# A change to a kernel

A Trainium2 kernel in raw Bass. Each change is traced through the code before it is run; then its result is given, and at the end why.

## The inputs

From the reference program:

~~~python
kernel_name = 'mk_seq_postln_d1_jaxref_r8_1f3d50'
~~~

The reference program's inputs, by name, type and shape:

~~~text
L0_attn_x: float32 [1, 2048, 128]
L0_attn_Wq: float32 [128, 1024]
L0_attn_Wk: float32 [128, 1024]
L0_attn_Wv: float32 [128, 256]
L0_attn_Wa: float32 [128, 8]
L0_attn_Wb: float32 [128, 8]
L0_attn_Wg: float32 [128, 256]
L0_attn_Wo: float32 [256, 128]
L0_attn_A_log: float32 [8]
L0_attn_dt_bias: float32 [8]
L0_attn_conv_q: float32 [1024, 4]
L0_attn_conv_k: float32 [1024, 4]
L0_attn_conv_v: float32 [256, 4]
L0_attn_o_norm_w: float32 [32]
L0_ffn_k0: bool [256, 512]
L0_ffn_k1: bool [512, 512]
L0_ffn_k2: bool [512, 128]
L0_ffn_s0: float32 []
L0_ffn_s1: float32 []
L0_ffn_s2: float32 []
~~~

## The kernel

This version passes the check below. Parts that the changes do not touch are left out, as marked.

~~~python
from contextlib import ExitStack
import concourse.bass as bass
from concourse import mybir
F32 = mybir.dt.float32
F16 = mybir.dt.float16
U8 = mybir.dt.uint8
ALU = mybir.AluOpType
ACT = mybir.ActivationFunctionType
AX = mybir.AxisListType
P = 128
C = 64
B = 32
GT = 512
TPG = GT // P
CPG = GT // C
TAPS = 4
EPS = 1e-5
NEG = -1e30
LN2 = 0.6931471805599453
def order(groups, heads, pairs):
    def prepare(s):
        out = []
        for m in range(pairs):
            if m < pairs - 1:
                out.append(("proj", s, m))
            if m >= 1:
                out.append(("silu", s, m - 1))
            if m >= 2:
                out.append(("norm2", s, m - 2))
        out += [("norm2", s, pairs - 2), ("proj", s, pairs - 1), ("silu", s, pairs - 1)]
        out += [("gate", s, jj) for jj in range(TPG // 2)]
        out.append(("logs", s, 0))
        out += [("vals", s, jj) for jj in range(TPG // 2)]
        for j in range(TPG):
            out.append(("decay", s, j))
            for hh in range(2):
                out.append(("scores", s, 2 * j + hh))
        out.append(("units", s, 0))
        for t in range(1, B):
            out.append(("invert", s, t))
        out.append(("blocks", s, 0))
        for j in range(TPG):
            out.append(("turn", s, j))
            out.append(("cross1", s, j))
            out.append(("cross2", s, j))
        return out
    def recur(s):
        out = []
        tail = finish(s)
        for c in range(CPG):
            if c % 2 == 0:
                out += [("keys", s, c // 2 * 2), ("keys", s, c // 2 * 2 + 1)]
            out += [("read", s, c), ("solve", s, c), ("state", s, c), ("outs", s, c)]
            if c % 2:
                out += tail[c // 2 * 6:c // 2 * 6 + 6]
        return out
    def finish(s):
        out = []
        for j in range(TPG):
            out += [("rms", s, j), ("mix", s, j), ("ln1", s, j), ("up", s, j), ("mid", s, j), ("down", s, j)]
        return out
    steps = []
    for s in range(groups):
        steps += prepare(s) + recur(s)
    return steps
def post_ln_block(nc, x, Wq, Wk, Wv, Wa, Wb, Wg, Wo, A_log, dt_bias, conv_q, conv_k, conv_v, o_norm_w,
                  k0, k1, k2, s0, s1, s2, out):
    T, D = x.shape
    H = A_log.shape[0]
    VD = Wv.shape[1] // H
    HV = H * VD
    F = k1.shape[0]
    assert D == P and Wq.shape[1] == H * P and HV == 2 * P and F == 4 * P and T % GT == 0
    NT = T // P
    NG = T // GT
    NP = H + 1
    HH = H // 2
    steps = order(NG, H, NP)
    side_use, tail_use = {}, {}
    for st in steps:
        name, s, i = st
        if (name == "norm2" and i == 0) or name in ("gate", "vals", "decay", "scores", "cross1", "cross2", "keys"):
            side_use[st] = len(side_use)
        if name in ("mix", "ln1", "up", "mid", "down"):
            tail_use[st] = len(tail_use)
            if name == "mix":
                tail_use[(name + "2", s, i)] = len(tail_use)
    side_steps, tail_steps = list(side_use), list(tail_use)
    side_count = {}
    for st in side_steps:
        side_count[st] = len([u for u in side_count if u[0] != "norm2"]) + (st[0] != "norm2")
    with ExitStack() as ctx:
        def sb(name, shape, dt=F32):
            return ctx.enter_context(nc.sbuf_tensor(name, shape, dt))
        def sem(name):
            return ctx.enter_context(nc.semaphore(name))
        bank = [ctx.enter_context(nc.psum_tensor(f"bank{i}", [P, 512], F32)) for i in range(8)]
        proj_bank, side_bank, tail_bank = bank[0:2], bank[2:4], bank[6:8]
        read_ps = bank[4][:, 0:HV]
        state_ps = bank[4][:, HV:2 * HV]
        solve_ps = bank[5][:, 0:HV]
        outs_ps = bank[5][:, HV:2 * HV]
        ident = sb("ident", [P, P])
        ones = sb("ones", [P, 1])
        eps = sb("eps", [P, 1])
# ... lines 106 to 108 left out
        wqk = sb("wqk", [P, 2, H * P])
        wv = sb("wv", [P, HV])
        wg = sb("wg", [P, HV])
        wab = sb("wab", [P, 2 * H])
        wo = sb("wo", [P, 2, P])
# ... lines 114 to 132 left out
        vT = sq
        lnn = sb("lnn", [P, 2, TPG * H])
        norm_k = sb("norm_k", [P, TPG * H])
        inv_q = [sb(f"inv_q{i}", [P, TPG * H]) for i in range(2)]
# ... lines 137 to 144 left out
        umat = [sb(f"umat{i}", [P, TPG, H, C]) for i in range(2)]
        t11 = sb("t11", [P, H, B])
        z21 = sb("z21", [P, H, B])
        nv = sb("nv", [P, TPG, HV])
        gate = [sb(f"gate{i}", [P, TPG, HV]) for i in range(2)]
        keyd = sb("keyd", [P, 2, H, P])
        state = sb("state", [P, 2, HV])
        state_g = sb("state_g", [P, HV])
        gpk = sb("gpk", [P, HV])
        gpq = sb("gpq", [P, HV])
        rhs = sb("rhs", [P, HV])
        sol = sb("sol", [P, HV])
        o_t = sb("o_t", [P, 2, HV])
        osq = sb("osq", [P, HV])
        oss = sb("oss", [P, H])
        orms = sb("orms", [P, H])
        oT = sb("oT", [P, 2, P])
        xres = sb("xres", [P, 2, P])
        x1 = sb("x1", [P, P])
        stats = sb("stats", [P, 6])
        mv = sb("mv", [P, 2])
        rstd = sb("rstd", [P, 1])
        xn = sb("xn", [P, 2, P])
        xh = sb("xh", [P, 2, P], F16)
        h1 = sb("h1", [P, 2, F], F16)
        h2 = sb("h2", [P, 2, F], F16)
        x3 = sb("x3", [P, P])
        fin = sb("fin", [P, 2, P])
        x_in = nmat[:, :, :, :].rearrange("p a h t -> p (a h t)").rearrange("p (n d) -> p n d", d=P)
        upto = keyd[:, 0, 0, :]
        in_chunk = keyd[:, 0, 1:3, :]
        tri_kq = keyd[:, 0, 3:5, :].rearrange("p a (w t) -> p a w t", w=2)
        k_raw = unit[:, :, :].rearrange("p i t -> p (i t)").bitcast(U8)
        k0_raw = k_raw[:, 0:2 * F].rearrange("p (a f) -> p a f", a=2)
        k1_raw = k_raw[:, 2 * F:6 * F].rearrange("p (a f) -> p a f", a=4)
        k2_raw = k_raw[:, 6 * F:6 * F + 4 * P].rearrange("p (a f) -> p a f", a=4)
        pre = amat[0][:, 0, :, :].rearrange("p h t -> p (h t)")[:, 0:2 * NT * H]
        mag = amat[0][:, 1, :, :].rearrange("p h t -> p (h t)")[:, 0:2 * NT * H]
        lnp = amat[0][:, 2, :, :].rearrange("p h t -> p (h t)")[:, 0:2 * NT * H]
        w0_raw = amat[0][:, 3, :, :].rearrange("p h t -> p (h t)").bitcast(F16).rearrange("p (a f) -> p a f", a=2)
        scratch = nc.dram_tensor("scratch", (2, 2, P, B * B), F32, kind="Internal").ap()
# ... lines 186 to 214 left out
        rms_step, rms_ln, rms_done, o_ready = sem("rms_step"), sem("rms_ln"), sem("rms_done"), sem("o_ready")
        tail_done = sem("tail_done")
# ... lines 217 to 222 left out
        NCONST = 12
        N_SMALL, N_W, N_MLP = 9, 6, 3
        def tile_heads(ap, tile):
            return ap[:, tile * H:(tile + 1) * H]
        def keys_of(buf, h):
            return buf[:, h, :, C:3 * C]
        def queries_of(buf, h):
            return buf[:, h, :, :].rearrange("p n (a t) -> p n a t", a=4)[:, :, 0:4:3, :]
        def conv_buf(s, m, w):
            if m == H:
                return vT[:, w, :]
            return keys_of(kq[s % 2], m) if w == 0 else q_conv[:, (NP * s + m) % 2, :]
        def like(ap, other):
            return ap.rearrange("p (n t) -> p n t", t=P) if len(other.shape) == 3 else ap
        def over(ap, n):
            return ap.unsqueeze(len(ap.shape)).to_broadcast(list(ap.shape) + [n])
        def heads(ap):
            return ap.rearrange("p (h v) -> p h v", v=VD)
        def wait_side(eng, step):
            eng.wait_ge(side_done, side_count[step])
            return side_bank[side_use[step] % 2]
        def wait_tail(eng, step):
            eng.wait_ge(tail_done, tail_use[step] + 1)
            return tail_bank[tail_use[step] % 2]
        def bank_read(step):
            name, s, i = step
            tile = TPG * s + i
            return {"norm2": (n2_max, s + 1), "gate": (gate_act, TPG // 2 * s + i + 1),
                    "vals": (nv_done, TPG // 2 * s + i + 1), "decay": (darg_done, tile + 1),
                    "scores": (scores_done, 2 * TPG * s + i + 1), "keys": (keyd_done, 2 * TPG * s + i + 1),
                    "cross1": (z21_done, tile + 1), "cross2": (u12_done, tile + 1),
                    "mix": (ot_done, tile + 1), "mix2": (ln_step, 3 * tile + 1), "ln1": (xlo_done, tile + 1),
                    "up": (h_lo, 2 * tile + 1), "mid": (h_lo, 2 * tile + 2), "down": (y_step, 3 * tile + 1)}[name]
        block = ctx.enter_context(nc.Block())
        @block.sync
# ... lines 258 to 279 left out
            def to_units(s, j):
                sp.wait_ge(scores_done, 2 * (TPG * s + j) + 2)
                for b in range(4):
                    u = (4 * j + b) * H
                    sp.dma_start(scratch[0, s % 2, u:u + H, :].rearrange("h (i t) -> i h t", t=B),
                                 nmat[b * B:(b + 1) * B, j, :, b % 2 * B:(b % 2 + 1) * B]).then_inc(unit_out, 16)
# ... lines 286 to 322 left out
        def _(pool):
            n_done = [0]
            def then_next(ins):
                n_done[0] += 1
                ins.then_inc(pool_done, 1)
                pool.wait_ge(pool_done, n_done[0])
# ... lines 329 to 362 left out
            def mlp_weights():
                pool.wait_ge(ld_mlp, 16 * N_MLP)
                pool.wait_ge(sgn_done, 1)
                pool.wait_ge(dg_done, 1)
                then_next(nc.gpsimd.tensor_scalar(w0_raw, k0_raw, 2.0, None, ALU.mult))
                then_next(nc.gpsimd.tensor_tensor(w0[:, :], w0_raw[:, 0, :], w0_raw[:, 1, :], ALU.subtract))
                nc.gpsimd.tensor_scalar(w2[:, :, :], k2_raw, 2.0, -1.0, ALU.mult, ALU.add)
                then_next(nc.gpsimd.tensor_scalar(w1[:, :, :], k1_raw, 2.0, -1.0, ALU.mult, ALU.add))
                nc.gpsimd.tensor_scalar(w0[:, :], w0[:, :], s_work[:, 1:2], None, ALU.mult)
                nc.gpsimd.tensor_scalar(w1[:, :, :], w1[:, :, :], s_work[:, 3:4], None, ALU.mult
                                        ).then_inc(mlpw_done, 1)
# ... lines 374 to 387 left out
            def squares(s, m):
                if m == H:
                    return
                for w in range(2):
# ... lines 392 to 395 left out
                    elif s > 0:
                        pool.wait_ge(side_done, side_count[("vals", s - 1, 1)])
                    if w == 0:
                        src, dst = keys_of(kq[s % 2], m), sq[:, w, :].rearrange("p (n t) -> p n t", t=P)
                    else:
                        src, dst = queries_of(kq[s % 2], m), sq[:, w, :].rearrange("p (n a t) -> p n a t", a=2, t=C)
                    nc.gpsimd.tensor_tensor(dst, src, src, ALU.mult).then_inc(sq_done, 1)
            def gates(s, jj):
                pool.wait_ge(gate_act, TPG // 2 * s + jj + 1)
                both = gate[s % 2][:, 2 * jj:2 * jj + 2, :].rearrange("p a (h v) -> p (a h) v", v=VD)
                nc.gpsimd.tensor_tensor(both, both, onw[:, :].unsqueeze(1).to_broadcast([P, 2 * H, VD]), ALU.mult
                                        ).then_inc(gate_done, 1)
            def decay(s, j):
                tile = TPG * s + j
                if tile >= 1:
# ... lines 411 to 421 left out
            def stateg(c):
                if c > 0:
                    pool.wait_ge(state_done, c)
                nc.gpsimd.tensor_tensor(heads(state_g[:, :]), heads(state[:, c % 2, :]),
                                        over(tile_heads(decay_end[:, c % 2], c // 2), VD), ALU.mult
                                        ).then_inc(stateg_done, 1)
# ... lines 428 to 443 left out
        def _(act):
# ... lines 445 to 476 left out
            def silu(s, m):
                pair = NP * s + m
                for w in range(2):
                    act.wait_ge(conv_step, 6 * pair + 4 + w + 1)
                    src = dst = conv_buf(s, m, w)
                    if m < H and w == 1:
                        dst = queries_of(kq[s % 2], m)
                        src = src.rearrange("p (n a t) -> p n a t", a=2, t=C)
                    nc.scalar.activation(dst, src, ACT.Silu).then_inc(silu_done, 1)
            def gates(s, jj):
                ps = wait_side(act, ("gate", s, jj))
                if s >= 2:
                    act.wait_ge(o_ready, TPG * (s - 1))
                nc.scalar.activation(gate[s % 2][:, 2 * jj:2 * jj + 2, :],
                                                ps[:, :].rearrange("p (a n) -> p a n", a=2), ACT.Silu
                                                ).then_inc(gate_act, 1)
            def logs(s):
                act.wait_ge(n2_max, s + 1)
                if s >= 1:
                    act.wait_ge(cneg_done, s)
                nc.scalar.activation(lnn[:, :, :], lnn[:, :, :], ACT.Ln).then_inc(log_done, 1)
                act.wait_ge(log_done, s + 1)
                if s >= 1:
                    act.wait_ge(nv_done, TPG // 2 * s)
                if s >= 2:
                    act.wait_ge(rms_step, 3 * TPG * (s - 1))
                nc.scalar.activation(norm_k[:, :], lnn[:, 0, :], ACT.Exp, scale=0.5)
                nc.scalar.activation(inv_q[s % 2][:, :], lnn[:, 1, :], ACT.Exp, scale=-0.5).then_inc(norms_done, 1)
            def decay(s, j):
                tile = TPG * s + j
                act.wait_ge(darg_done, tile + 1)
                nc.scalar.activation(dec[:, tile % 2], dec[:, tile % 2], ACT.Exp).then_inc(dec_done, 1)
                act.wait_ge(dec_done, tile + 1)
                if s >= 2:
                    act.wait_ge(keyd_done, 2 * TPG * (s - 1))
                nc.scalar.activation(dend[s % 2][:, j, :], dec[:, tile % 2, :, C - 1], ACT.Copy).then_inc(dend_done, 1)
            def cross1(s, j):
                tile = TPG * s + j
                ps = wait_side(act, ("cross1", s, j))
                if tile >= 1:
                    act.wait_ge(side_done, side_count[("cross2", (tile - 1) // TPG, (tile - 1) % TPG)])
                for a in range(2):
                    rows = slice(C * a + B, C * a + C)
                    last = nc.scalar.activation(z21[rows], ps[rows, 0:HV].rearrange("p (h t) -> p h t", t=B), ACT.Copy)
                last.then_inc(z21_done, 1)
            def cross2(s, j):
                ps = wait_side(act, ("cross2", s, j))
                for a in range(2):
                    rows = slice(C * a, C * a + B)
                    last = nc.scalar.activation(umat[s % 2][rows, j, :, B:C],
                                                ps[rows, 0:HV].rearrange("p (h t) -> p h t", t=B), ACT.Copy,
                                                scale=-1.0)
                last.then_inc(u12_done, 1)
            def solve(s, i):
                c = CPG * s + i
                rows = slice(C * (c % 2), C * (c % 2) + C)
                act.wait_ge(solve_done, c + 1)
                if c >= 2:
                    act.wait_ge(outs_done, c - 1)
                nc.scalar.activation(sol[rows, :], solve_ps[rows, :], ACT.Copy).then_inc(sol_done, 1)
            def rms(s, j):
                tile = TPG * s + j
                act.wait_ge(rms_step, 3 * tile + 3)
                nc.scalar.activation(orms[:, :], oss[:, :], ACT.Ln, scale=1.0 / VD, bias=eps[:, 0:1]
                                     ).then_inc(rms_ln, 1)
                act.wait_ge(rms_ln, tile + 1)
                nc.scalar.activation(orms[:, :], orms[:, :], ACT.Exp, scale=-0.5).then_inc(rms_done, 1)
            def mix(s, j):
                tile = TPG * s + j
                ps = wait_tail(act, ("mix", s, j))
                if tile >= 1:
                    act.wait_ge(tail_done, tail_use[("mix2", (tile - 1) // TPG, (tile - 1) % TPG)] + 1)
                nc.scalar.activation(oT[:, :, :], ps[:, 0:HV].rearrange("p (a t) -> p a t", a=2), ACT.Copy
                                                ).then_inc(ot_done, 1)
                act.wait_ge(ln_step, 3 * tile + 3)
                nc.scalar.activation(rstd[:, :], mv[:, 1:2], ACT.Ln, bias=eps[:, 0:1]).then_inc(ln_ln, 1)
                act.wait_ge(ln_ln, tile + 1)
                nc.scalar.activation(rstd[:, :], rstd[:, :], ACT.Exp, scale=-0.5).then_inc(rstd_done, 1)
            def ln1(s, j):
                tile = TPG * s + j
                ps = wait_tail(act, ("ln1", s, j))
                if tile >= 1:
                    act.wait_ge(tail_done, tail_use[("up", (tile - 1) // TPG, (tile - 1) % TPG)] + 1)
                nc.scalar.activation(xh[:, 0, :], ps[:, 0:P], ACT.Copy).then_inc(xh_done, 1)
            def up(s, j):
                tile = TPG * s + j
                ps = wait_tail(act, ("up", s, j))
                if tile >= 1:
                    act.wait_ge(tail_done, tail_use[("mid", (tile - 1) // TPG, (tile - 1) % TPG)] + 1)
                nc.scalar.activation(h1[:, 0, :], ps[:, :], ACT.Relu).then_inc(h_hi, 1)
            def mid(s, j):
                tile = TPG * s + j
                ps = wait_tail(act, ("mid", s, j))
                if tile >= 1:
                    act.wait_ge(tail_done, tail_use[("down", (tile - 1) // TPG, (tile - 1) % TPG)] + 1)
                nc.scalar.activation(h2[:, 0, :], ps[:, :], ACT.Relu).then_inc(h_hi, 1)
            def down(s, j):
                tile = TPG * s + j
                act.wait_ge(y_step, 3 * tile + 3)
                nc.scalar.activation(rstd[:, :], mv[:, 1:2], ACT.Ln, bias=eps[:, 0:1]).then_inc(y_ln, 1)
                act.wait_ge(y_ln, tile + 1)
                nc.scalar.activation(rstd[:, :], rstd[:, :], ACT.Exp, scale=-0.5).then_inc(y_rstd, 1)
            do = {"proj": proj, "silu": silu, "gate": gates, "decay": decay, "cross1": cross1, "cross2": cross2,
                  "solve": solve, "rms": rms, "mix": mix, "ln1": ln1, "up": up, "mid": mid, "down": down}
            for name, s, i in steps:
                if name == "logs":
                    logs(s)
                elif name in do:
                    do[name](s, i)
        @block.vector
        def _(dve):
            n_done = [0]
            def then_next(ins):
                n_done[0] += 1
                ins.then_inc(dve_done, 1)
                dve.wait_ge(dve_done, n_done[0])
# ... lines 593 to 601 left out
            then_next(vec.tensor_scalar(s_work[:, 4:5], s_work[:, 0:1], s_work[:, 2:3], 64.0, ALU.mult, ALU.mult))
            vec.tensor_scalar(s_work[:, 5:6], s_work[:, 4:5], s_in[:, 2:3], None, ALU.mult).then_inc(sgn_done, 1)
            dve.wait_ge(consts, 2)
            dve.wait_ge(z_ps, 1)
# ... lines 606 to 621 left out
            then_next(vec.scalar_tensor_tensor(out=lnb_v, in0=pre_ab[:, :, H:2 * H], scalar=0.0,
                                               in1=lnp_ab[:, :, H:2 * H], op0=ALU.min, op1=ALU.subtract
                                               ))
            vec.tensor_scalar(lnb[:, :], lnb[:, :], LN2, None, ALU.add).then_inc(g_done, 1)
            dve.wait_ge(g_done, 1)
            dve.wait_ge(dg_done, 1)
            vec.tensor_tensor(lnb[:, :], lnb[:, :], bank[5][:, 0:P], ALU.subtract).then_inc(lnb_done, 1)
            def proj(s, m):
                pair = NP * s + m
                slot = pair % 2
                for tap in range(TAPS - 1):
                    for w in range(2):
                        dst = conv_buf(s, m, w)
                        if tap == 0:
                            dve.wait_ge(tap_done, 2 * pair + w + 1)
                            dve.wait_ge(halo_in, 2 * pair + w + 1)
                        else:
                            dve.wait_ge(conv_step, 6 * pair + 2 * (tap - 1) + w + 1)
                        vec.scalar_tensor_tensor(out=dst, in0=like(raw[:, slot, w, tap:tap + GT], dst),
                                                 scalar=taps[:, 2 * m + w, tap:tap + 1], in1=dst,
                                                 op0=ALU.mult, op1=ALU.add).then_inc(conv_step, 1)
            def logs(s):
                last = side_use[("norm2", s, 0)]
                dve.wait_ge(n2_done, 2 * H * (s + 1))
                if s >= 1:
                    dve.wait_ge(norms_done, s)
                    dve.wait_ge(cneg_done, s)
                vec.tensor_scalar(lnn[:, :, :], side_bank[last % 2][:, 0:2 * TPG * H].rearrange("p (w n) -> p w n", w=2),
                                  1e-12, None, ALU.max).then_inc(n2_max, 1)
                dve.wait_ge(log_done, s + 1)
                if s >= 1:
                    dve.wait_ge(dmask_done, TPG * s)
                vec.tensor_tensor(cneg[:, :], lnb[:, TPG * H * s:TPG * H * (s + 1)], lnn[:, 0, :], ALU.subtract
                                  ).then_inc(cneg_done, 1)
            def vals(s, jj):
                ps = wait_side(dve, ("vals", s, jj))
                dve.wait_ge(norms_done, s + 1)
                if s >= 1:
                    dve.wait_ge(rhs_done, CPG * s)
                vec.tensor_tensor(nv[:, 2 * jj:2 * jj + 2, :].rearrange("p a (h v) -> p (a h) v", v=VD),
                                             ps[:, :].rearrange("p (h v) -> p h v", v=VD),
                                             over(norm_k[:, 2 * H * jj:2 * H * (jj + 1)], VD), ALU.mult
                                             ).then_inc(nv_done, 1)
            def decay(s, j):
                tile = TPG * s + j
                ps = wait_side(dve, ("decay", s, j))
                dve.wait_ge(dmask_done, tile + 1)
                vec.tensor_tensor(dec[:, tile % 2], ps[:, :].rearrange("p (h t) -> p h t", t=C),
                                             dec[:, tile % 2], ALU.add).then_inc(darg_done, 1)
            def scores(s, i):
                j, hh = i // 2, i % 2
                tile = TPG * s + j
                hs = slice(HH * hh, HH * hh + HH)
                ps = wait_side(dve, ("scores", s, i))[:, :].rearrange("p (h w t) -> p h w t", w=2, t=C)
                dve.wait_ge(dec_done, tile + 1)
                if s >= 1:
                    dve.wait_ge(unit_out, 16 * 4 * TPG * s)
                    dve.wait_ge(side_done, side_count[("cross1", s - 1, TPG - 1)])
                if s >= 2:
                    dve.wait_ge(outs_done, CPG * (s - 1))
                vec.tensor_tensor(nmat[:, j, hs, :], ps[:, :, 0, :], dec[:, tile % 2, hs, :], ALU.mult)
                vec.tensor_tensor(amat[s % 2][:, j, hs, :], ps[:, :, 1, :], dec[:, tile % 2, hs, :],
                                             ALU.mult).then_inc(scores_done, 1)
            def invert(s, t):
                base = 63 * s
                if t == 1:
                    dve.wait_ge(unit_in, 16 * (s + 1))
                    vec.memset(unit[:, :, :].rearrange("p i t -> p (i t)")[:, 0:B * B:B + 1], 1.0).then_inc(inv_step, 1)
                dve.wait_ge(inv_step, base + 2 * t - 1)
                cut = prod[:, 0:t * t].rearrange("p (r i) -> p r i", i=t)
                vec.tensor_tensor(cut, unit[:, 0:t, 0:t], unit[:, 0:t, t].unsqueeze(1).to_broadcast([P, t, t]),
                                  ALU.mult).then_inc(inv_step, 1)
                dve.wait_ge(inv_step, base + 2 * t)
                vec.tensor_reduce(unit[:, 0:t, t], cut, AX.X, ALU.add, negate=True).then_inc(inv_step, 1)
            def turn(s, j):
                tile = TPG * s + j
                dve.wait_ge(block_in, 16 * 4 * TPG * (s + 1))
                if tile >= 1:
                    dve.wait_ge(z21_done, tile)
                for a in range(2):
                    rows = slice(C * a, C * a + B)
                    last = vec.transpose(t11[rows], umat[s % 2][rows, j, :, 0:B])
                last.then_inc(t11_done, 1)
            def keys(s, i):
                j, hh = i // 2, i % 2
                tile = TPG * s + j
                ps = wait_side(dve, ("keys", s, i))
                dve.wait_ge(dend_done, tile + 1)
                if tile >= 2:
                    dve.wait_ge(state_mm, 2 * (tile - 1))
                vec.tensor_tensor(keyd[:, tile % 2, HH * hh:HH * hh + HH, :],
                                             ps[:, :].rearrange("p (h k) -> p h k", k=P),
                                             over(dend[s % 2][:, j, HH * hh:HH * hh + HH], P), ALU.mult
                                             ).then_inc(keyd_done, 1)
            def read(s, i):
# ... lines 717 to 720 left out
                k_rows = slice(C * (1 - a), C * (2 - a))
                vec.tensor_tensor(heads(gpk[rows, :]), heads(read_ps[k_rows, :]),
                                  over(tile_heads(decay_kq[k_rows, a], tile), VD), ALU.mult).then_inc(gp_step, 1)
                vec.tensor_tensor(heads(gpq[rows, :]), heads(read_ps[rows, :]),
                                  over(tile_heads(decay_kq[rows, a], tile), VD), ALU.mult).then_inc(gp_step, 1)
                dve.wait_ge(gp_step, 2 * c + 1)
                dve.wait_ge(nv_done, TPG // 2 * (s + 1))
                if c >= 2:
                    dve.wait_ge(solve_done, c - 1)
                vec.tensor_tensor(rhs[rows, :], nv[rows, tile % TPG, :], gpk[rows, :], ALU.subtract
                                  ).then_inc(rhs_done, 1)
            def new_state(s, i):
                c = CPG * s + i
                dve.wait_ge(state_mm, c + 1)
                dve.wait_ge(stateg_done, c + 1)
                vec.tensor_tensor(state[:, (c + 1) % 2, :], state_ps, state_g[:, :], ALU.add).then_inc(state_done, 1)
            def outs(s, i):
                c = CPG * s + i
                tile = c // 2
                rows = slice(C * (c % 2), C * (c % 2) + C)
                dve.wait_ge(outs_done, c + 1)
                dve.wait_ge(gp_step, 2 * c + 2)
                if tile >= 2:
                    dve.wait_ge(o_ready, tile - 1)
                    dve.wait_ge(tail_done, tail_use[("mix", (tile - 2) // TPG, (tile - 2) % TPG)] + 1)
                vec.tensor_tensor(o_t[rows, tile % 2, :], outs_ps[rows, :], gpq[rows, :], ALU.add
                                  ).then_inc(o_done, 1)
            def rms(s, j):
                tile = TPG * s + j
                o = o_t[:, tile % 2, :]
                dve.wait_ge(o_done, 2 * tile + 2)
                dve.wait_ge(norms_done, s + 1)
                vec.tensor_tensor(heads(o), heads(o), over(tile_heads(inv_q[s % 2], j), VD), ALU.mult
                                  ).then_inc(rms_step, 1)
                dve.wait_ge(rms_step, 3 * tile + 1)
                vec.tensor_tensor(osq[:, :], o, o, ALU.mult).then_inc(rms_step, 1)
                dve.wait_ge(rms_step, 3 * tile + 2)
                if tile >= 1:
                    dve.wait_ge(rms_done, tile)
                vec.tensor_reduce(oss[:, :], heads(osq[:, :]), AX.X, ALU.add).then_inc(rms_step, 1)
                dve.wait_ge(gate_done, TPG // 2 * (s + 1))
                then_next(vec.tensor_tensor(o, o, gate[s % 2][:, j, :], ALU.mult))
                dve.wait_ge(rms_done, tile + 1)
                vec.tensor_tensor(heads(o), heads(o), over(orms[:, :], VD), ALU.mult).then_inc(o_ready, 1)
            def layer_stats(src, step_sem, base):
                vec.bn_stats(stats[:, :], src).then_inc(step_sem, 1)
                dve.wait_ge(step_sem, base + 2)
                vec.bn_aggr(mv[:, :], stats[:, :]).then_inc(step_sem, 1)
            def mix(s, j):
                tile = TPG * s + j
                ps = wait_tail(dve, ("mix2", s, j))
                dve.wait_ge(xres_in[tile % 2], 16 * (tile // 2 + 1))
                vec.tensor_tensor(x1[:, :], ps[:, 0:P], xres[:, tile % 2, :], ALU.add
                                             ).then_inc(ln_step, 1)
                dve.wait_ge(ln_step, 3 * tile + 1)
                layer_stats(x1[:, :], ln_step, 3 * tile)
                dve.wait_ge(ln_step, 3 * tile + 3)
                dve.wait_ge(rstd_done, tile + 1)
                vec.tensor_scalar(xn[:, j % 2, :], x1[:, :], mv[:, 0:1], rstd[:, 0:1], ALU.subtract, ALU.mult
                                  ).then_inc(xn_done, 1)
            def ln1(s, j):
                tile = TPG * s + j
                ps = wait_tail(dve, ("ln1", s, j))
                dve.wait_ge(xh_done, tile + 1)
                vec.tensor_tensor(xh[:, 1, :], ps[:, 0:P], xh[:, 0, :], ALU.subtract
                                             ).then_inc(xlo_done, 1)
            def hidden(name, s, j, buf):
                ps = wait_tail(dve, (name, s, j))
                dve.wait_ge(h_hi, 2 * (TPG * s + j) + (2 if name == "mid" else 1))
                vec.scalar_tensor_tensor(out=buf[:, 1, :], in0=ps[:, :], scalar=0.0, in1=buf[:, 0, :],
                                                    op0=ALU.max, op1=ALU.subtract).then_inc(h_lo, 1)
            def down(s, j):
                tile = TPG * s + j
                ps = wait_tail(dve, ("down", s, j))
                vec.scalar_tensor_tensor(out=x3[:, :], in0=ps[:, 0:P], scalar=s_work[:, 5:6],
                                                    in1=xn[:, tile % 2, :], op0=ALU.mult, op1=ALU.add
                                                    ).then_inc(y_step, 1)
                dve.wait_ge(y_step, 3 * tile + 1)
                layer_stats(x3[:, :], y_step, 3 * tile)
                dve.wait_ge(y_step, 3 * tile + 3)
                dve.wait_ge(y_rstd, tile + 1)
                if tile >= 2:
                    dve.wait_ge(stored[tile % 2], 16 * (tile // 2))
                vec.tensor_scalar(fin[:, tile % 2, :], x3[:, :], mv[:, 0:1], rstd[:, 0:1], ALU.subtract, ALU.mult
                                  ).then_inc(fin_done, 1)
# ... lines 806 to 816 left out
        def _(pe):
# ... lines 818 to 842 left out
            pe.wait_ge(lnb_done, 1)
            def take_side(step):
                n = side_use[step]
                if n >= 2:
                    pe.wait_ge(*bank_read(side_steps[n - 2]))
                return side_bank[n % 2]
            def take_tail(step):
                n = tail_use[step]
                if n >= 2:
                    pe.wait_ge(*bank_read(tail_steps[n - 2]))
                return tail_bank[n % 2]
            def proj(s, m):
                pair = NP * s + m
                for w in range(2):
                    if pair >= 1:
                        pe.wait_ge(tap_done, 2 * (pair - 1) + w + 1)
                    wt = wqk[:, w, m * P:(m + 1) * P] if m < H else wv[:, w * P:(w + 1) * P]
                    mm(proj_bank[w][:, :], wt, xT[:, s * GT:(s + 1) * GT], start=True, stop=True
                       ).then_inc(proj_done, 1)
            def norm2(s, m):
                if m == 0:
                    take_side(("norm2", s, 0))
                ps = side_bank[side_use[("norm2", s, 0)] % 2]
                for w in range(2):
                    n = 2 * (H * s + m) + w
                    pe.wait_ge(sq_done, n + 1)
                    for j in range(TPG):
                        col = (w * TPG + j) * H + m
                        last = mm(ps[:, col:col + 1], sq[:, w, j * P:(j + 1) * P], ones[:, 0:1], start=True, stop=True)
                    last.then_inc(n2_done, 1)
            def gates(s, jj):
                ps = take_side(("gate", s, jj))
                for a in range(2):
                    t0 = s * GT + (2 * jj + a) * P
                    last = mm(ps[:, a * HV:(a + 1) * HV], xT[:, t0:t0 + P], wg[:, :], start=True, stop=True)
                last.then_inc(side_done, 1)
            def vals(s, jj):
                ps = take_side(("vals", s, jj))
                pe.wait_ge(silu_done, 2 * NP * (s + 1))
                for a in range(2):
                    for w in range(2):
                        last = nc.tensor.transpose(ps[:, a * HV + w * P:a * HV + (w + 1) * P],
                                                   vT[:, w, (2 * jj + a) * P:(2 * jj + a + 1) * P], ident[:, :])
                last.then_inc(side_done, 1)
            def decay(s, j):
                ps = take_side(("decay", s, j))
                pe.wait_ge(gtri_done, TPG * s + j + 1)
                mm(ps[:, :], same_chunk[:, :], g_tri[:, :, :].rearrange("p h t -> p (h t)"), start=True, stop=True
                   ).then_inc(side_done, 1)
            def scores(s, i):
                j, hh = i // 2, i % 2
                ps = take_side(("scores", s, i))
                for h in range(HH):
                    for a in range(2):
                        tile_kq = kq[s % 2][:, HH * hh + h, j, :]
                        k_cols = tile_kq[:, C * (1 + a):C * (2 + a)]
                        q_cols = tile_kq[:, 3 * C * a:3 * C * a + C]
                        dst = ps[a * C:(a + 1) * C, h * 2 * C:(h + 1) * 2 * C]
                        mm(dst[:, 0:C], k_cols, k_cols, start=True, stop=True)
                        last = mm(dst[:, C:2 * C], k_cols, q_cols, start=True, stop=True)
                last.then_inc(side_done, 1)
            def cross1(s, j):
                ps = take_side(("cross1", s, j))
                pe.wait_ge(t11_done, TPG * s + j + 1)
                for a in range(2):
                    src, dst = slice(C * a, C * a + B), slice(C * a + B, C * a + C)
                    for h in range(H):
                        last = mm(ps[dst, h * B:(h + 1) * B], nmat[src, j, h, B:C], t11[src, h, :],
                                  start=True, stop=True)
                last.then_inc(side_done, 1)
            def cross2(s, j):
                ps = take_side(("cross2", s, j))
                pe.wait_ge(z21_done, TPG * s + j + 1)
                for a in range(2):
                    src, dst = slice(C * a + B, C * a + C), slice(C * a, C * a + B)
                    for h in range(H):
                        last = mm(ps[dst, h * B:(h + 1) * B], z21[src, h, :], umat[s % 2][src, j, h, B:C],
                                  start=True, stop=True)
                last.then_inc(side_done, 1)
            def keys(s, i):
                j, hh = i // 2, i % 2
                ps = take_side(("keys", s, i))
                for h in range(HH):
                    last = nc.tensor.transpose(ps[:, h * P:(h + 1) * P],
                                               kq[s % 2][:, HH * hh + h, j, C:3 * C], ident[:, :])
                last.then_inc(side_done, 1)
            def read(s, i):
                c = CPG * s + i
                if c > 0:
                    pe.wait_ge(state_done, c)
                for h in range(H):
                    last = mm(read_ps[:, h * VD:(h + 1) * VD], kq[s % 2][:, h, i // 2, i % 2 * P:(i % 2 + 1) * P],
                              state[:, c % 2, h * VD:(h + 1) * VD], start=True, stop=True)
                last.then_inc(read_done, 1)
            def solve(s, i):
                c = CPG * s + i
                rows = slice(C * (c % 2), C * (c % 2) + C)
                pe.wait_ge(rhs_done, c + 1)
                pe.wait_ge(u12_done, c // 2 + 1)
                if c >= 1:
                    pe.wait_ge(o_done, c)
                for h in range(H):
                    last = mm(solve_ps[rows, h * VD:(h + 1) * VD], umat[s % 2][rows, i // 2, h, :],
                              rhs[rows, h * VD:(h + 1) * VD], start=True, stop=True)
                last.then_inc(solve_done, 1)
            def new_state(s, i):
                c = CPG * s + i
                rows = slice(C * (c % 2), C * (c % 2) + C)
                pe.wait_ge(sol_done, c + 1)
                pe.wait_ge(gp_step, 2 * c + 2)
                pe.wait_ge(keyd_done, 2 * (c // 2) + 2)
                for h in range(H):
                    last = mm(state_ps[:, h * VD:(h + 1) * VD], keyd[rows, c // 2 % 2, h, :],
                              sol[rows, h * VD:(h + 1) * VD], start=True, stop=True)
                last.then_inc(state_mm, 1)
            def outs(s, i):
                c = CPG * s + i
                rows = slice(C * (c % 2), C * (c % 2) + C)
                for h in range(H):
                    last = mm(outs_ps[rows, h * VD:(h + 1) * VD], amat[s % 2][rows, i // 2, h, :],
                              sol[rows, h * VD:(h + 1) * VD], start=True, stop=True)
                last.then_inc(outs_done, 1)
            def mix(s, j):
                tile = TPG * s + j
                ps = take_tail(("mix", s, j))
                pe.wait_ge(o_ready, tile + 1)
                for w in range(2):
                    last = nc.tensor.transpose(ps[:, w * P:(w + 1) * P], o_t[:, tile % 2, w * P:(w + 1) * P], ident[:, :])
                last.then_inc(tail_done, 1)
                ps = take_tail(("mix2", s, j))
                pe.wait_ge(ot_done, tile + 1)
                for w in range(2):
                    last = mm(ps[:, 0:P], oT[:, w, :], wo[:, w, :], start=(w == 0), stop=(w == 1))
                last.then_inc(tail_done, 1)
            def ln1(s, j):
                ps = take_tail(("ln1", s, j))
                pe.wait_ge(xn_done, TPG * s + j + 1)
                nc.tensor.transpose(ps[:, 0:P], xn[:, j % 2, :], ident[:, :]).then_inc(tail_done, 1)
            def up(s, j):
                ps = take_tail(("up", s, j))
                pe.wait_ge(xlo_done, TPG * s + j + 1)
                pe.wait_ge(mlpw_done, 1)
                for f in range(4):
                    cols = slice(f * P, (f + 1) * P)
                    for part in range(2):
                        last = mm(ps[:, cols], w0[:, cols], xh[:, part, :], start=(part == 0), stop=(part == 1))
                last.then_inc(tail_done, 1)
            def mid(s, j):
                ps = take_tail(("mid", s, j))
                pe.wait_ge(h_lo, 2 * (TPG * s + j) + 1)
                for f in range(4):
                    cols = slice(f * P, (f + 1) * P)
                    for k in range(4):
                        for part in range(2):
                            last = mm(ps[:, cols], w1[:, k, cols], h1[:, part, k * P:(k + 1) * P],
                                      start=(k == 0 and part == 0), stop=(k == 3 and part == 1))
                last.then_inc(tail_done, 1)
            def down(s, j):
                ps = take_tail(("down", s, j))
                pe.wait_ge(h_lo, 2 * (TPG * s + j) + 2)
                for k in range(4):
                    for part in range(2):
                        last = mm(ps[:, 0:P], h2[:, part, k * P:(k + 1) * P], w2[:, k, :],
                                  start=(k == 0 and part == 0), stop=(k == 3 and part == 1))
                last.then_inc(tail_done, 1)
            do = {"proj": proj, "norm2": norm2, "gate": gates, "vals": vals, "decay": decay, "scores": scores,
                  "cross1": cross1, "cross2": cross2, "keys": keys, "read": read, "solve": solve,
# ... lines 1010 to 1013 left out
_NAMES = ("L0_attn_x L0_attn_Wq L0_attn_Wk L0_attn_Wv L0_attn_Wa L0_attn_Wb L0_attn_Wg L0_attn_Wo L0_attn_A_log "
          "L0_attn_dt_bias L0_attn_conv_q L0_attn_conv_k L0_attn_conv_v L0_attn_o_norm_w L0_ffn_k0 L0_ffn_k1 "
          "L0_ffn_k2 L0_ffn_s0 L0_ffn_s1 L0_ffn_s2").split()
def kernel(**inputs):
# ... lines 1018 to 1022 left out
    for name in _NAMES:
# ... lines 1024 to 1029 left out
        args.append(nc.dram_tensor(f"in_{name}", a.shape, mybir.dt.from_np(a.dtype), kind="ExternalInput").ap())
    T, D = arrays["in_L0_attn_x"].shape
    args.append(nc.dram_tensor("out", (T, D), F32, kind="ExternalOutput").ap())
# ... lines 1033 to 1036 left out
~~~

## The check

Each version is built for the chip and then run in the instruction-level simulator with its race detector on. The run must end, and the outputs must be finite and agree with the reference within bounds. A version can fail by a data race, a semaphore race, a deadlock, NaN or inf, wrong values, a read of memory that it has not written, or a refusal by the build. The simulator fills memory that was never written with NaN and refuses most reads of bytes that still belong to an earlier tile.

## Change 1, to the kernel above

~~~diff
--- before.py
+++ after.py
@@ -17,8 +17,11 @@
 EPS = 1e-5
 NEG = -1e30
 LN2 = 0.6931471805599453
+def weave(a, b):
+    at = sorted([((k + 0.5) / len(a), 0, k) for k in range(len(a))] + [((k + 0.5) / len(b), 1, k) for k in range(len(b))])
+    return [(a, b)[which][k] for _, which, k in at]
 def order(groups, heads, pairs):
-    def prepare(s):
+    def project(s):
         out = []
         for m in range(pairs):
             if m < pairs - 1:
@@ -28,41 +31,37 @@
             if m >= 2:
                 out.append(("norm2", s, m - 2))
         out += [("norm2", s, pairs - 2), ("proj", s, pairs - 1), ("silu", s, pairs - 1)]
-        out += [("gate", s, jj) for jj in range(TPG // 2)]
-        out.append(("logs", s, 0))
-        out += [("vals", s, jj) for jj in range(TPG // 2)]
+        return out + [("gate", s, jj) for jj in range(TPG // 2)]
+    def solve_for(s):
+        first = [("logs", s, 0)] + [("vals", s, jj) for jj in range(TPG // 2)]
         for j in range(TPG):
-            out.append(("decay", s, j))
+            first.append(("decay", s, j))
             for hh in range(2):
-                out.append(("scores", s, 2 * j + hh))
-        out.append(("units", s, 0))
-        for t in range(1, B):
-            out.append(("invert", s, t))
-        out.append(("blocks", s, 0))
+                first.append(("scores", s, 2 * j + hh))
+        first.append(("units", s, 0))
+        second = [("invert", s, t) for t in range(1, B)] + [("blocks", s, 0)]
+        third = []
         for j in range(TPG):
-            out.append(("turn", s, j))
-            out.append(("cross1", s, j))
-            out.append(("cross2", s, j))
-        return out
-    def recur(s):
+            third += [("turn", s, j), ("cross1", s, j), ("cross2", s, j)]
+        return first, second, third
+    def recur(s, tail=None):
         out = []
-        tail = finish(s)
         for c in range(CPG):
             if c % 2 == 0:
                 out += [("keys", s, c // 2 * 2), ("keys", s, c // 2 * 2 + 1)]
             out += [("read", s, c), ("solve", s, c), ("state", s, c), ("outs", s, c)]
-            if c % 2:
-                out += tail[c // 2 * 6:c // 2 * 6 + 6]
+            if c % 2 and tail:
+                out += tail[c // 2]
         return out
     def finish(s):
-        out = []
-        for j in range(TPG):
-            out += [("rms", s, j), ("mix", s, j), ("ln1", s, j), ("up", s, j), ("mid", s, j), ("down", s, j)]
-        return out
-    steps = []
-    for s in range(groups):
-        steps += prepare(s) + recur(s)
-    return steps
+        return [[(name, s, j) for name in ("rms", "mix", "ln1", "up", "mid", "down")] for j in range(TPG)]
+    steps = project(0) + sum(solve_for(0), [])
+    for s in range(groups - 1):
+        steps += weave(recur(s), project(s + 1))
+        first, second, third = solve_for(s + 1)
+        tail = finish(s)
+        steps += weave(first, tail[0]) + tail[1] + weave(second, tail[2]) + tail[3] + third
+    return steps + recur(groups - 1, finish(groups - 1))
 def post_ln_block(nc, x, Wq, Wk, Wv, Wa, Wb, Wg, Wo, A_log, dt_bias, conv_q, conv_k, conv_v, o_norm_w,
                   k0, k1, k2, s0, s1, s2, out):
     T, D = x.shape
@@ -154,8 +153,8 @@
         gpq = sb("gpq", [P, HV])
         rhs = sb("rhs", [P, HV])
         sol = sb("sol", [P, HV])
-        o_t = sb("o_t", [P, 2, HV])
-        osq = sb("osq", [P, HV])
+        o_t = sb("o_t", [P, TPG, HV])
+        osq = gpk
         oss = sb("oss", [P, H])
         orms = sb("orms", [P, H])
         oT = sb("oT", [P, 2, P])
@@ -168,7 +167,7 @@
         xh = sb("xh", [P, 2, P], F16)
         h1 = sb("h1", [P, 2, F], F16)
         h2 = sb("h2", [P, 2, F], F16)
-        x3 = sb("x3", [P, P])
+        x3 = x1
         fin = sb("fin", [P, 2, P])
         x_in = nmat[:, :, :, :].rearrange("p a h t -> p (a h t)").rearrange("p (n d) -> p n d", d=P)
         upto = keyd[:, 0, 0, :]
@@ -740,14 +739,14 @@
                 rows = slice(C * (c % 2), C * (c % 2) + C)
                 dve.wait_ge(outs_done, c + 1)
                 dve.wait_ge(gp_step, 2 * c + 2)
-                if tile >= 2:
-                    dve.wait_ge(o_ready, tile - 1)
-                    dve.wait_ge(tail_done, tail_use[("mix", (tile - 2) // TPG, (tile - 2) % TPG)] + 1)
-                vec.tensor_tensor(o_t[rows, tile % 2, :], outs_ps[rows, :], gpq[rows, :], ALU.add
+                if s >= 1:
+                    dve.wait_ge(o_ready, tile - TPG + 1)
+                    dve.wait_ge(tail_done, tail_use[("mix", s - 1, i // 2)] + 1)
+                vec.tensor_tensor(o_t[rows, tile % TPG, :], outs_ps[rows, :], gpq[rows, :], ALU.add
                                   ).then_inc(o_done, 1)
             def rms(s, j):
                 tile = TPG * s + j
-                o = o_t[:, tile % 2, :]
+                o = o_t[:, tile % TPG, :]
                 dve.wait_ge(o_done, 2 * tile + 2)
                 dve.wait_ge(norms_done, s + 1)
                 vec.tensor_tensor(heads(o), heads(o), over(tile_heads(inv_q[s % 2], j), VD), ALU.mult
@@ -967,7 +966,7 @@
                 ps = take_tail(("mix", s, j))
                 pe.wait_ge(o_ready, tile + 1)
                 for w in range(2):
-                    last = nc.tensor.transpose(ps[:, w * P:(w + 1) * P], o_t[:, tile % 2, w * P:(w + 1) * P], ident[:, :])
+                    last = nc.tensor.transpose(ps[:, w * P:(w + 1) * P], o_t[:, tile % TPG, w * P:(w + 1) * P], ident[:, :])
                 last.then_inc(tail_done, 1)
                 ps = take_tail(("mix2", s, j))
                 pe.wait_ge(ot_done, tile + 1)
~~~

### Trace

1. Hunks in order.
 - `weave(a, b)` is new: it merges two step lists by relative position.
 - `order` is rewritten. `prepare` splits into `project` and `solve_for`, `recur` takes an optional `tail`, and `finish` returns four lists of six. The issue order of every engine changes, and with it `side_use` and the side bank numbers.
 - `o_t` grows from `[P, 2, HV]` to `[P, TPG, HV]`; `osq = gpk`.
 - `x3 = x1`.
 - DVE `outs` and `rms` index `o_t` by `tile % TPG`, and the `outs` waits now look back one group.
 - PE `mix` reads `o_t` with `tile % TPG`.

2. Shapes. `keys` views a 512-column bank as `(h k)` with k = 128, so HH = 4, H = 8, VD = 32, NP = 9. The line `lnb[:, :] ... bank[5][:, 0:P]` makes NT*H = 128, so NT = 16 and NG = 4. The loop `for s in range(groups - 1)` therefore runs three times.

3. Space. `o_t` gains 2 * 256 * 4 = 2048 bytes per partition, `osq` returns 1024 and `x3` returns 512. The net is +512 bytes. The full total cannot be formed from the printed lines and the growth is small.

4. Does `osq = gpk` overwrite a value still needed? The `rhs` op reads `gpk[rows, :]` and increments `rhs_done`. PE `solve` waits `rhs_done >= c + 1`, and its successors lead to `outs_done`, `o_done`, and the wait `o_done >= 2 * tile + 2` in `rms`. So both chunks of the tile have finished with `gpk` before the square is written. In the other direction, the reduce reads `osq` and raises `rms_step` to 3*tile+3. ACT waits for it, and DVE then waits `rms_done >= tile + 1` before leaving `rms`. A later `read` thus finds the reduce complete.

5. Does `x3 = x1` collide? The op writing `xn` is the last reader of x1. It increments `xn_done`, on which PE `ln1` waits, and `down` on DVE waits for a `tail_done` that follows it. Next, `fin` of tile t reads x3 and `mix` of t+1 writes x1. Between them DVE runs `rms` of t+1 and waits on its own `rms_step`, an increment that comes after `fin` in the strict FIFO that the Trainium skill describes for VectorE (PSUM page). The write also waits for mix2, which rests on `o_ready` of t+1. No gap here.

6. `o_t` slots. With s = 1, i = 0, tile = 4 writes slot 0. The waits are `o_ready >= 4 - 4 + 1 = 1` and `tail_done` for `("mix", 0, 0)`, the transpose that read slot 0. For s = 3, i = 7, tile = 15, slot 3, the wait is `o_ready >= 12` and mix (2, 3). Those steps precede in the list, since all of `finish(s)` is placed before `recur(s + 1)`. Slot reuse is ordered.

7. Now the first weave, `weave(recur(0), project(1))`. `recur` has 4 * 10 = 40 steps, with `keys` at positions 0, 1, 10, 11, 20, 21, 30, 31. `project` with 9 pairs yields 23 steps from the loop (8 proj, 8 silu, 7 norm2), then norm2 7, proj 8, silu 8 and two gates: 28 steps. Its start is proj0, proj1, silu0, proj2, silu1, norm2 0. So `("norm2", 1, 0)` is index 5, with key 5.5/28 = 0.196.
 - keys(0,2): 10.5/40 = 0.2625
 - keys(0,3): 11.5/40 = 0.2875
 - norm2(1,1), index 8: 8.5/28 = 0.304
 - norm2(1,7), index 23: 23.5/28 = 0.839
 The two `keys` steps of tile 1 fall between norm2 0 and norm2 1 of the next group.

8. Side uses for those steps. Group 0 before the weave takes norm2 (0), gates (1, 2), vals (3, 4), four times decay plus two scores (5 to 16), and eight cross steps (17 to 24). Then keys(0,0) = 25, keys(0,1) = 26, norm2(1,0) = 27, keys(0,2) = 28, keys(0,3) = 29. Only `i == 0` of norm2 gets a number, yet all eight heads write that bank: `ps = side_bank[side_use[("norm2", s, 0)] % 2]`, bank index 1.

9. What does PE wait for at keys(0,3)? `take_side` computes n = 29 and executes `pe.wait_ge(*bank_read(side_steps[27]))`. `bank_read` of `("norm2", 1, 0)` is `(n2_max, s + 1)` = `(n2_max, 2)`. The value 1 came from DVE `logs(0)`. The second increment is at the head of DVE `logs(1)`, behind `dve.wait_ge(n2_done, 2 * H * (s + 1))` = 32.

10. Can `n2_done` reach 32? Each `norm2(s, m)` adds 2, so group 0 gives 16 and norm2(1,0) makes 18. The other 14 come from norm2(1,1) to norm2(1,7), which PE emits only after keys(0,3) in its own program. PE is held at `n2_max >= 2` ahead of them. Moreover `logs(1)` stands after the whole weave in the DVE list, behind DVE `keys(0,3)`, whose `wait_side` needs the `side_done` of the held PE transposes. The cycle closes both ways.

11. Did the former order avoid this by construction? There, norm2 0 was followed only by the other norm2 steps and then by gate 0 (n+1) and gate 1 (n+2). Gate 1's wait on `n2_max` had every norm2 already issued ahead of it, and DVE reached `logs` with no further need of PE. The new order puts a pair of `keys` inside that window, and later three pairs in all. Nothing in `side_use` or `take_side` was altered to exempt the long-lived norm bank.

12. Anything met earlier? Up to PE's halt, project(1) writes `kq[1]`, the other half of the double buffer, while recur(0) reads `kq[0]`. norm2(1,0) takes its bank after `keyd_done >= 1`, the reader of use 25. Early `sq` writes for s = 1 wait on `side_count[("vals", 0, 1)]`, and that side step lies in the past. Parts of `proj`, `squares` and `read` are left out and cannot be judged. No printed line shows an unordered access before the halt.

13. Weighing. The aliases and the four-slot `o_t` are ordered. The blocked wait of steps 9 and 10 depends on program order alone, so it occurs on every schedule in the first of three weaves. PE should stop at keys(0,3) waiting for `n2_max` = 2, with DVE behind it waiting for `side_done`. The forecast is a deadlock.

Verdict before the run: it deadlocks (chance of passing: 3 in 100).

### Result

The version deadlocked.

~~~text
DeadlockException: Deadlock detected!
simulate(): machine quiescent with 41 timeline(s) still parked — deadlock:
  core 0 I-120: parked on SemWait { wait: SyncWait { sync_type: semaphore, id: 143, ant_name: Some("scores_done"), wait_mode: sem_ge_imm, wait_value: Some(10), wait_reg: None }, receive_overhead_ns: 0 }
  core 0 I-1376: parked on SemWait { wait: SyncWait { sync_type: semaphore, id: 158, ant_name: Some("solve_done"), wait_mode: sem_ge_imm, wait_value: Some(3), wait_reg: None }, receive_overhead_ns: 4 }
  core 0 I-2877: parked on SemWait { wait: SyncWait { sync_type: semaphore, id: 131, ant_name: Some("side_done"), wait_mode: sem_ge_imm, wait_value: Some(28), wait_reg: None }, receive_overhead_ns: 11 }
  core 0 I-5683: parked on SemWait { wait: SyncWait { sync_type: semaphore, id: 132, ant_name: Some("n2_max"), wait_mode: sem_ge_imm, wait_value: Some(2), wait_reg: None }, receive_overhead_ns: 29 }
[cut]
~~~

## Trying a fix

Steps 7 to 10 found this fault. `n2_max` 2 is PE at keys(0,3); `side_done` 28 is DVE's `wait_side` there, `solve_done` 3 ACT's solve(0,2), `scores_done` 10 SP's to_units(1,0). The message is cut. Norm sums need a bank outside the side rotation.

~~~diff
--- before.py
+++ after.py
@@ -79,5 +79,5 @@
     for st in steps:
         name, s, i = st
-        if (name == "norm2" and i == 0) or name in ("gate", "vals", "decay", "scores", "cross1", "cross2", "keys"):
+        if name in ("gate", "vals", "decay", "scores", "cross1", "cross2", "keys"):
             side_use[st] = len(side_use)
         if name in ("mix", "ln1", "up", "mid", "down"):
@@ -641,10 +641,9 @@
                                                  op0=ALU.mult, op1=ALU.add).then_inc(conv_step, 1)
             def logs(s):
-                last = side_use[("norm2", s, 0)]
                 dve.wait_ge(n2_done, 2 * H * (s + 1))
                 if s >= 1:
                     dve.wait_ge(norms_done, s)
                     dve.wait_ge(cneg_done, s)
-                vec.tensor_scalar(lnn[:, :, :], side_bank[last % 2][:, 0:2 * TPG * H].rearrange("p (w n) -> p w n", w=2),
+                vec.tensor_scalar(lnn[:, :, :], tail_bank[0][:, 0:2 * TPG * H].rearrange("p (w n) -> p w n", w=2),
                                   1e-12, None, ALU.max).then_inc(n2_max, 1)
                 dve.wait_ge(log_done, s + 1)
@@ -860,7 +859,7 @@
                        ).then_inc(proj_done, 1)
             def norm2(s, m):
-                if m == 0:
-                    take_side(("norm2", s, 0))
-                ps = side_bank[side_use[("norm2", s, 0)] % 2]
+                if m == 0 and s >= 2:
+                    pe.wait_ge(*bank_read(("mid", s - 2, TPG - 1)))
+                ps = tail_bank[0]
                 for w in range(2):
                     n = 2 * (H * s + m) + w
@@ -965,4 +964,6 @@
                 tile = TPG * s + j
                 ps = take_tail(("mix", s, j))
+                if j == 0:
+                    pe.wait_ge(n2_max, min(s + 2, NG))
                 pe.wait_ge(o_ready, tile + 1)
                 for w in range(2):
~~~

No tail step stands between norm2(s+1,0) and logs(s+1), so `tail_bank[0]` is free there. Six tail uses per tile make mid its last user before, and mix its first after; both handovers get a wait on an earlier step. Keys then wait only for short-lived readers. No space is added. The risk lies in left-out SP and Pool code, which may name the removed `side_use` key or order steps differently; the printed waits all look backward. Chance of passing: 83 in 100.

The patched version passed the check.

The pass confirms that a bank outside the side rotation removes the cycle, and the weave stays whole. The patch cures the fault. The wait on mid's reader repeats one PE made at down; neither new wait was tested alone, and the patched version was not run on a chip. That `tail_bank[0]` is free for group 0, whose `norm2` gets no new wait, rests on set-up lines that are left out. "Norm sums need a bank outside" is too strong: another step order would also do. Naming SP's to_units(1,0) rests on left-out call lines, so it is likely.

## Why change 1 failed

The rule comes from the code. `take_side` makes use n wait for the reader of use n-2, and all eight `norm2` heads of a group share one use. In the passing kernel every norm2 of a group preceded gate 1, the first step to wait on that group's `n2_max`. A chip would hang too, since the cycle lies in program order and semaphore counts; not run.

The trace in hindsight. Steps 7 to 10 decided it, and their numbers hold when recounted. The deadlock showed nothing about the aliases `osq = gpk` and `x3 = x1` or the four-slot `o_t`; the patch leaves all three as they were, so the patched version's pass supports steps 4 to 6, in the simulator only. Step 12 left `proj`, `squares` and `read` open because lines were left out; the verdict did not rest on them.

To carry over. When steps of two phases are interleaved over a rotating PSUM bank pair, check each bank held over several steps: the second later use must not be issued before the last producer that the bank's reader waits for, nor before any producer that the reader's engine waits for on its way to that read.
